# A change to a kernel

A Trainium2 kernel in Tile for eight cores. Each change is traced through the code before it is run; then its result is given, and at the end why.

## The inputs

From the reference program:

~~~python
kernel_name = 'mk_seq_preln_d2_jaxref_r8_4c7b14'
~~~

The reference program's inputs, by name, type and shape, before any split over the cores:

~~~text
L0_attn_z: bfloat16 [4, 1024, 128]
L0_attn_W_qkv: bfloat16 [384, 128]
L0_ffn_w_gate: bfloat16 [352, 128]
L0_ffn_w_up: bfloat16 [352, 128]
L0_ffn_w_down: bfloat16 [128, 352]
L1_attn_w_qkv: bfloat16 [384, 128]
L1_attn_w_out: bfloat16 [128, 128]
L1_attn_b_out: bfloat16 [128]
L1_ffn_router_w: bfloat16 [128, 8]
L1_ffn_w1: bfloat16 [8, 128, 512]
L1_ffn_w2: bfloat16 [8, 512, 128]
L1_ffn_bias: bfloat16 [1, 1, 128]
~~~

## The kernel

This version passes the check below. Parts that the changes do not touch are left out, as marked.

~~~python
import ml_dtypes
import numpy as np
import concourse.bass as bass
import concourse.tile as tile
from concourse import mybir
F32 = mybir.dt.float32
BF = mybir.dt.bfloat16
I32 = mybir.dt.int32
U32 = mybir.dt.uint32
AF = mybir.ActivationFunctionType
OP = mybir.AluOpType
AX = mybir.AxisListType
NPBF = ml_dtypes.bfloat16
SCALE = float(1.0 / np.sqrt(np.float32(8.0)))
EPS = 1e-5
SAFE = 76.0
GROUPS = [list(range(8))]
def input_shard_spec():
    return {"L0_attn_z": (("core_a", "core_b"), None, None)}
def _consts():
    ident = np.eye(128, dtype=np.float32)
    padp = np.zeros((128, 4, 144), np.float32)
# ... lines 23 to 27 left out
    e8 = np.zeros((128, 32), np.float32)
# ... lines 29 to 33 left out
    jmask = np.zeros((128, 2), np.float32)
# ... lines 35 to 39 left out
    io8 = np.tile(np.arange(8, dtype=np.float32)[None], (128, 1))
# ... lines 41 to 60 left out
def _masks():
    k = np.arange(128)[:, None]
    q = np.arange(128)[None]
    big = np.float32(-3e38)
    out = np.zeros((2, 128, 2, 128), np.float32)
    for par in range(2):
        out[par, :, 0] = np.where(k <= q, 0, big)
        out[par, :, 1] = np.where(k < q, 0, big) if par == 0 else np.where(k <= q, 0, big)
    return out.astype(NPBF)
# ... lines 70 to 74 left out
    one = np.ones((128, 128), np.float32)
# ... lines 76 to 87 left out
def kernel(tc: tile.TileContext, ins: dict, outs: list) -> None:
    nc = tc.nc
    PE, DVE, ACT, POOL, SP = nc.tensor, nc.vector, nc.scalar, nc.gpsimd, nc.sync
# ... lines 91 to 99 left out
    with ExitStack() as es:
        cp = es.enter_context(tc.tile_pool(name="cp", bufs=1))
        wk = es.enter_context(tc.tile_pool(name="wk", bufs=2))
        ep = es.enter_context(tc.tile_pool(name="ep", bufs=6))
        pp = es.enter_context(tc.tile_pool(name="pp", bufs=1, space=bass.MemoryType.PSUM))
        def ps_sc(name):
            return pp.tile([128, 2, 512], F32, tag="sc", bufs=3, name=name)
        def ps_av(name):
            return pp.tile([128, 512], F32, tag="av", bufs=1, name=name)
        def ps_ms(name):
            return pp.tile([128, 512], F32, tag="ms", bufs=1, name=name)
        ACT.preload_act_table_set("exp_and_others")
        z = ins["L0_attn_z"]
        x_all = cp.tile([128, 4, 2, 128], BF, name="x_all")
        zv = z[0].rearrange("(n p r) d -> r p n d", p=128, r=2)
        ident = cp.tile([128, 128], BF, name="ident")
        big = cp.tile([128, big_np.shape[1]], BF, name="big")
        small = cp.tile([128, small_np.shape[1]], F32, name="small")
        w0 = cp.tile([128, 3, 128], BF, name="w0")
# ... lines 119 to 125 left out
        ident = ident[:]
        padp = big[:, 0:576].rearrange("p (g c) -> p g c", g=4)
        e8 = big[:, 576:608]
# ... lines 129 to 131 left out
        jmask = small[:, 9:11]
# ... lines 133 to 141 left out
        wq_p = cp.tile([128, 4, 128], BF, name="wq_p")
        wk_p = cp.tile([128, 4, 128], BF, name="wk_p")
        mhalf = cp.tile([128, 4], F32, name="mhalf")
        e_t = cp.tile([128, 16], F32, name="e_t")
        vp0 = cp.tile([128, 2, 4, 16, 32], BF, tag="vp0", name="vp0")
        negm = cp.tile([128, 4, 512], BF, name="negm")
        def ln_stats(blocks):
            nb = len(blocks)
            st = wk.tile([128, nb, 6], F32, tag=f"st{nb}", name="st")
            mv = wk.tile([128, nb, 2], F32, tag=f"mv{nb}", name="mv")
            rs = wk.tile([128, 2, nb], F32, tag=f"rs{nb}", name="rs")
            for i, b in enumerate(blocks):
                DVE.bn_stats(out=st[:, i, :], in_=b)
            for i in range(nb):
                DVE.bn_aggr(out=mv[:, i, :], in_=st[:, i, :])
            POOL.tensor_scalar(out=rs[:, 0, :], in0=mv[:, :, 1], scalar1=EPS, scalar2=None, op0=OP.add)
            POOL.tensor_tensor(out=rs[:, 1, :], in0=rs[:, 0, :], in1=mhalf[:, 0:nb], op=OP.pow)
            return mv, rs
        def ln_apply(o, x, mv, rs, i):
            DVE.tensor_scalar(
                out=o, in0=x, scalar1=mv[:, i, 0:1], scalar2=rs[:, 1, i : i + 1], op0=OP.subtract, op1=OP.mult
            )
        last_q = [None]
        def fp4_steps(x, o, cols, tag, eng=DVE, eng2=None):
            eng2 = eng2 or eng
            nbk = cols // 16
            am = wk.tile([128, 2, nbk], F32, tag=tag + "am", name="am")
            s, inv = am[:, 0, :], am[:, 1, :]
            xb = x.rearrange("p (b k) -> p b k", k=16)
            DVE.tensor_reduce(out=s, in_=xb, axis=AX.X, op=OP.max, apply_absolute_value=True)
            DVE.tensor_scalar(out=s, in0=s, scalar1=1.0 / 6.0, scalar2=1e-12, op0=OP.mult, op1=OP.max)
            DVE.reciprocal(out=inv, in_=s)
            DVE.tensor_scalar(out=inv, in0=inv, scalar1=1.0 - 2.0**-22, scalar2=None, op0=OP.mult)
            v = wk.tile([128, cols], F32, tag=tag + "v", name="fv")
            m = wk.tile([128, cols], F32, tag=tag + "m", name="fm")
            vb = v[:].rearrange("p (b k) -> p b k", k=16)
            eng.tensor_tensor(out=vb, in0=xb, in1=inv.unsqueeze(2).to_broadcast([128, nbk, 16]), op=OP.mult)
            yield
            DVE.tensor_scalar(
                out=m[:].bitcast(I32), in0=v[:].bitcast(I32), scalar1=0x7F800000, scalar2=None, op0=OP.bitwise_and
            )
            DVE.tensor_scalar(out=m[:], in0=m[:], scalar1=1.0, scalar2=1.5 * 2.0**22, op0=OP.max, op1=OP.mult)
            eng.tensor_tensor(out=v[:], in0=v[:], in1=m[:], op=OP.add)
            eng2.tensor_tensor(out=v[:], in0=v[:], in1=m[:], op=OP.subtract)
            last_q[0] = eng2.tensor_tensor(
                out=o.rearrange("p (b k) -> p b k", k=16),
                in0=vb,
                in1=s.unsqueeze(2).to_broadcast([128, nbk, 16]),
                op=OP.mult,
            )
        def fp4(*a):
            for _ in fp4_steps(*a):
                pass
        z0 = cp.tile([128, 2, 4, 128], BF, name="z0")
        zT = cp.tile([128, 2, 512], BF, name="zT")
        zTo = cp.tile([128, 512], BF, name="zTo")
        k0 = [cp.tile([128, 2, 512], BF, tag=f"k_{g}", name=f"k0_{g}") for g in range(4)]
        q0 = [cp.tile([128, 2, 512], BF, tag=f"q_{g}", name=f"q0_{g}") for g in range(4)]
        wq_c = cp.tile([128, 128], BF, name="wq_c")
        wk_c = cp.tile([128, 128], BF, name="wk_c")
        wv_c = cp.tile([128, 128], BF, name="wv_c")
        def fill_w0():
            w0t = ps_ms("w0t")
            for c in range(3):
                PE.matmul(w0t[:, c * 128 : (c + 1) * 128], lhsT=w0[:, c, :], rhs=ident, start=True, stop=True)
            wc_v = w0t[:, 0:384].rearrange("p (h w d) -> p w h d", w=3, d=8)
            wp_v = w0t[:, 0:384].rearrange("p (j g w d) -> p w g j d", j=4, g=4, w=3)
            h8 = lambda t: t[:].rearrange("p (h d) -> p h d", d=8)
            p8 = lambda t: t[:].rearrange("p g (j r) -> p g j r", j=4)[:, :, :, 0:8]
            for g in range(4):
                ACT.copy(out=p8(wk_p)[:, g], in_=wp_v[:, 1, g])
                ACT.copy(out=p8(wq_p)[:, g], in_=wp_v[:, 0, g])
            ACT.copy(out=h8(wv_c), in_=wc_v[:, 2])
            ACT.copy(out=h8(wq_c), in_=wc_v[:, 0])
            ACT.copy(out=h8(wk_c), in_=wc_v[:, 1])
        def q_proj(gs, lo, hi, shift, alloc=ps_ms, first=False):
            qp = alloc("qp")
            w = hi - lo
            for i, g in enumerate(gs):
                PE.matmul(
                    qp[:, i * w : (i + 1) * w],
                    lhsT=wq_p[:, g, :],
                    rhs=zT[:, bass.ds(par_pe, 1), lo:hi] if first else zTo[:, lo:hi],
                    start=True,
                    stop=not shift,
                )
                if shift:
                    PE.matmul(
                        qp[:, i * w : (i + 1) * w], lhsT=ident, rhs=negm[:, g, lo:hi], start=False, stop=True
                    )
            for i, g in enumerate(gs):
                for jp in range(2):
                    DVE.tensor_scalar(
                        out=q0[g][:, jp, lo:hi],
                        in0=qp[:, i * w : (i + 1) * w],
                        scalar1=jmask[:, jp : jp + 1],
                        scalar2=None,
                        op0=OP.mult,
                    )
        def q_late():
            qp = ps_sc("qp")
            for g in range(1, 4):
                o = qp[:, g // 3, (g % 2 == 0) * 256 : (g % 2 == 0) * 256 + 256]
                PE.matmul(o, lhsT=wq_p[:, g, :], rhs=zTo[:, 256:512], start=True, stop=False)
                PE.matmul(o, lhsT=ident, rhs=negm[:, g, 256:512], start=False, stop=True)
            for g in range(1, 4):
                o = qp[:, g // 3, (g % 2 == 0) * 256 : (g % 2 == 0) * 256 + 256]
                for jp in range(2):
                    DVE.tensor_scalar(
                        out=q0[g][:, jp, 256:512], in0=o, scalar1=jmask[:, jp : jp + 1], scalar2=None, op0=OP.mult
                    )
        def k_proj(g, h, eng):
            lo, hi = h * 256, (h + 1) * 256
            kp = ps_ms("kp")
            for r in range(2):
                PE.matmul(
                    kp[:, r * 256 : (r + 1) * 256], lhsT=wk_p[:, g, :], rhs=zT[:, r, lo:hi], start=True, stop=True
                )
            kv = kp[:].rearrange("p (r c) -> p r c", r=2)
            if eng is ACT:
                ACT.activation(out=k0[g][:, :, lo:hi], in_=kv, func=AF.Identity, bias=onescol)
            else:
                return DVE.tensor_scalar(out=k0[g][:, :, lo:hi], in0=kv, scalar1=onescol, scalar2=None, op0=OP.add)
# ... lines 265 to 281 left out
        peak = cp.tile([128, 1], BF, name="peak")
        row = cp.tile([1, 96], F32, name="row")
        flagi = cp.tile([1, 1], I32, name="flagi")
        sqs = [None] * 3
        def score_squares(i):
            b = ps_ms("bk")
            if i < 2:
                PE.matmul(b[:], lhsT=wk_c[:], rhs=zT[:, i, :], start=True, stop=True)
            else:
                PE.matmul(b[:], lhsT=wq_c[:], rhs=zTo[:], start=True, stop=True)
            sqs[i] = wk.tile([128, 512], BF, tag="sq", bufs=3, name="sq")
            DVE.tensor_copy(out=sqs[i][:], in_=b[:])
            return POOL.tensor_tensor(out=sqs[i][:], in0=sqs[i][:], in1=sqs[i][:], op=OP.mult)
        def score_norms():
            nk = ps_ms("nk")
            for i in range(3):
                PE.matmul(
# ... lines 299 to 302 left out
                    stop=True,
                    tile_position=(0, 32 * i),
                    skip_group_check=True,
                )
            for i in range(3):
                DVE.tensor_reduce(
                    out=peak[32 * i : 32 * i + 16, :], in_=nk[32 * i : 32 * i + 16, :], axis=AX.X, op=OP.max
                )
        def score_flag():
            bs = ps_ms("bs")
            PE.matmul(bs[0:1, 0:128], lhsT=peak[:], rhs=ident, start=True, stop=True)
            DVE.tensor_copy(out=row[:], in_=bs[0:1, 0:96])
            DVE.tensor_tensor(out=row[:, 0:16], in0=row[:, 0:16], in1=row[:, 32:48], op=OP.max)
            DVE.tensor_tensor(out=row[:, 0:16], in0=row[:, 0:16], in1=row[:, 64:80], op=OP.mult)
            DVE.tensor_reduce(out=row[:, 16:17], in_=row[:, 0:16], axis=AX.X, op=OP.max)
            DVE.tensor_scalar(
                out=flagi[:], in0=row[:, 16:17], scalar1=(SAFE / SCALE) ** 2, scalar2=None, op0=OP.is_gt
            )
        def find_max():
            for g in range(4):
                q_proj([g], 0, 512, False)
                mx = wk.tile([128, 4, 128], BF, tag="mx_f", bufs=1, name="mx_f")
                DVE.memset(mx[:], 0.0)
                for n in range(4):
                    for j in range(4):
                        fs = ps_sc("fs")
                        for r in range(2):
                            PE.matmul(
                                fs[:, r, :],
                                lhsT=q0[g][32 * j : 32 * j + 32, j % 2, n * 128 : (n + 1) * 128],
                                rhs=k0[g][32 * j : 32 * j + 32, r, :],
                                start=True,
                                stop=True,
                                tile_position=(32 * j, 0),
                            )
                        DVE.tensor_reduce(
                            out=mx[:, n, 32 * j + 8 : 32 * j + 9], in_=fs[:], axis=AX.XY, op=OP.max, negate=True
                        )
                    ft = ps_ms("ft")
                    PE.matmul(ft[:, 0:128], lhsT=mx[:, n, :], rhs=ident, start=True, stop=True)
                    DVE.tensor_copy(out=negm[:, g, n * 128 : (n + 1) * 128], in_=ft[:, 0:128])
        pend = []
        def flush():
            while pend:
                pend.pop(0)()
        def pair(av, g, kt, qf, vt, parts, first, last, mask, after=None, into=None):
            cols = sum(p[3] for p in parts)
            es = []
            for jp in range(2):
                ps = ps_sc("s")
                c = 0
                for r, n, qlo, qn in parts:
                    for t in range(2):
                        PE.matmul(
                            ps[:, t, c : c + qn],
                            lhsT=kt[64 * t : 64 * t + 64, r, n * 128 : (n + 1) * 128],
                            rhs=qf(jp)[64 * t : 64 * t + 64, qlo : qlo + qn],
                            start=not mask or c == 0,
                            stop=not mask,
                            tile_position=(64 * t, 0),
                            skip_group_check=bool(mask),
                        )
                    c += qn
                if mask:
                    for t in range(2):
                        PE.matmul(
                            ps[:, t, :].rearrange("p (a c) -> p a c", a=2)[:, :, 0:128],
                            lhsT=ident,
                            rhs=msk[:, parts[0][0], :].unsqueeze(1).to_broadcast([128, 2, 128]),
                            start=False,
                            stop=True,
                            skip_group_check=True,
                        )
                e = into[jp] if into else ep.tile([128, 2, 512], BF, tag="e", name="e")
                ACT.activation(out=e[:, :, 0:cols], in_=ps[:, :, 0:cols], func=AF.Exp, scale=SCALE)
                es.append(e)
            flush()
            def weigh():
                c = 0
                for i, (r, n, qlo, qn) in enumerate(parts):
                    alo = qlo % 256
                    for t in range(2):
                        for jp in range(2):
                            j = jp + 2 * t
                            PE.matmul(
                                av[32 * j : 32 * j + 32, alo : alo + qn],
                                lhsT=e8 if vt is None else vt[:, r, n, 4 * j + g, :],
                                rhs=es[jp][:, t, c : c + qn],
                                start=first and i == 0,
                                stop=last and i == len(parts) - 1,
                                tile_position=(0, 32 * j),
                                skip_group_check=True,
                            )
                    c += qn
                if after is not None:
                    after()
            if into is None:
                pend.append(weigh)
            return es
        def finish(av, g, ys, part=None):
            if part is None:
                DVE.tensor_copy(out=ys[:, g, :], in_=av[:, 0:256])
            else:
                DVE.tensor_tensor(out=ys[:, g, :], in0=av[:, 0:256], in1=part, op=OP.add)
        def normalise(ys, out_t):
            ps = ps_ms("op")
            for b in range(2):
                for g in range(4):
                    PE.matmul(
                        ps[:, b * 144 : (b + 1) * 144],
                        lhsT=ys[:, g, b * 128 : (b + 1) * 128],
                        rhs=padp[:, g, :],
                        start=g == 0,
                        stop=g == 3,
                    )
            pv = ps[:, 0:288].rearrange("p (b c) -> p b c", b=2)
            rd = wk.tile([128, 2, 16], F32, tag="rd", name="rd")
            DVE.reciprocal(out=rd[:], in_=pv[:, :, 128:144])
            DVE.tensor_tensor(
                out=out_t[:].rearrange("p b (h d) -> p b h d", d=8),
                in0=pv[:, :, 0:128].rearrange("p b (h d) -> p b h d", d=8),
                in1=rd[:].unsqueeze(3).to_broadcast([128, 2, 16, 8]),
                op=OP.mult,
            )
        def l0_units(s, g, ys, alloc=ps_av):
            avs = []
            def one(n, into=None):
                if n == 0 and not avs:
                    avs.append(alloc("av"))
                av = avs[0]
                return pair(
                    av, g, k0[g], lambda jp: q0[g][:, jp, :], vp0,
                    [(r, n, s * 256, 256) for r in range(2)], n == 0, n == 3, False,
                    (lambda: finish(av, g, ys)) if n == 3 else None, into,
                )
            return [lambda into=None, n=n: one(n, into) for n in range(4)]
        def run(thunks, hooks=None, last=True):
            for i, t in enumerate(thunks):
                t()
                if hooks and i in hooks:
                    hooks[i]()
            if last:
                flush()
        def transpose2(x, tag):
            ps = ps_ms("tp")
            for b in range(2):
                PE.matmul(ps[:, b * 128 : (b + 1) * 128], lhsT=x[:, b, :], rhs=ident, start=True, stop=True)
            o = wk.tile([128, 256], BF, tag=tag, name="tps")
            DVE.tensor_copy(out=o[:], in_=ps[:, 0:256])
            return o
        hq = [cp.tile([128, 384], BF, name=f"hq{b}") for b in range(2)]
        wqz = cp.tile([128, 1152], BF, name="wqz")
        wgu = cp.tile([128, 2, 352], BF, name="wgu")
        wdt = cp.tile([128, 3, 128], BF, name="wdt")
        w1t = cp.tile([128, 3, 128], BF, name="w1t")
        w1x = cp.tile([128, 2, 128], BF, name="w1x")
        wot = cp.tile([128, 128], BF, name="wot")
        def quant_weights():
            qw = [
                fp4_steps(wall[:, lo:hi], wqz[:, lo:hi], hi - lo, "fh" if hi - lo == 352 else "fl", POOL)
                for lo, hi in ((0, 352), (352, 704), (704, 1056), (1056, 1120))
            ]
            for a, b in ((0, 1), (2, 3)):
                for _ in range(2):
                    next(qw[a], None)
                    yield
                    next(qw[b], None)
                    yield
        def turn_ffn():
            ps = ps_sc("wt")
            for i in range(2):
                for c in range(3):
                    PE.matmul(
                        ps[:, i, c * 128 : (c + 1) * 128],
                        lhsT=wqz[:, i * 384 + c * 128 : i * 384 + (c + 1) * 128],
                        rhs=ident,
                        start=True,
                        stop=True,
                    )
            DVE.tensor_copy(out=wgu[:], in_=ps[:, :, 0:352])
# ... lines 483 to 502 left out
        x2 = [cp.tile([128, 2, 128], F32, name=f"x2_{s}") for s in range(2)]
        z3T = [cp.tile([128, 256], BF, name=f"z3T_{s}") for s in range(2)]
        z3e = [cp.tile([128, 8, 256], BF, name=f"z3e_{s}") for s in range(2)]
        z3p = [cp.tile([128, 256], BF, name=f"z3p_{s}") for s in range(2)]
        kk = cp.tile([128, 2, 512], BF, name="kk")
        kr = cp.tile([128, 2, 512], BF, name="kr")
        qm = [[cp.tile([128, 1024], BF, name=f"qm_0{jp}") for jp in range(2)], None]
        qr = [[cp.tile([128, 1024], BF, name=f"qr_0{jp}") for jp in range(2)], None]
        def ffn(s, yn):
            x1 = cp.tile([128, 2, 128], F32, name=f"x1_{s}")
# ... lines 513 to 515 left out
            zf = wk.tile([128, 2, 128], F32, tag="zf", bufs=1, name="zf")
            for b in range(2):
                ln_apply(zf[:, b, :], x1[:, b, :], mv, rs, b)
            xq = wk.tile([128, 2, 128], BF, tag="xq", bufs=1, name="xq")
# ... lines 520 to 522 left out
            hT = wk.tile([128, 2, 3, 128], BF, tag="hT", bufs=1, name="hT")
            gus = []
            for b in range(2):
# ... lines 526 to 534 left out
                ex = wk.tile([128, 352], F32, tag="ex", name="ex")
                ACT.activation(out=ex[:], in_=gu[:, 0, 0:352], func=AF.Tanh, scale=0.5)
                gus.append((gu, ex))
            for b in range(2):
                gu, ex = gus[b]
                h = wk.tile([128, 352], F32, tag="h", name="h")
# ... lines 541 to 573 left out
            z3 = wk.tile([128, 2, 128], BF, tag="z3", bufs=1, name="z3")
# ... lines 575 to 587 left out
        def l1_proj(s, r, wide=False):
            if r:
                DVE.tensor_copy(out=z3p[s][:], in_=z3e[s][:, bass.ds(partner, 1), :])
            src = z3p[s] if r else z3T[s]
            cs = slice(s * 256, (s + 1) * 256)
            lo = 0 if r == 0 else 1
            C = rot[:, r, 0, cs]
            S = rot[:, r, 1, cs]
            def mms(p, w):
                for c in range(lo, 2):
                    PE.matmul(p[:, c * 256 : (c + 1) * 256], lhsT=w[:, c, :], rhs=src[:], start=True, stop=True)
            def vmm(v):
                for n in range(2):
                    PE.matmul(
                        v[:, n * 128 : (n + 1) * 128],
                        lhsT=src[:, n * 128 : (n + 1) * 128],
                        rhs=w1t[:, 2, :],
                        start=True,
                        stop=True,
                    )
            if wide:
                two = ps_sc("pw")
                a, b = two[:, 0, :], two[:, 1, :]
                v = two[:, 0, 0:256] if r else ps_ms("pv")[:]
                mms(a, w1t)
                mms(b, w1x)
                vmm(v)
            else:
                a = ps_ms("pa")[:]
                mms(a, w1t)
            DVE.tensor_copy(out=kk[:, r, cs], in_=a[:, 256:512])
            if r == 0:
                qa = wk.tile([128, 256], BF, tag="qa", name="qa")
                qb = wk.tile([128, 256], BF, tag="qb", name="qb")
                DVE.tensor_copy(out=qa[:], in_=a[:, 0:256])
            if not wide:
                b = ps_ms("pb")[:]
                mms(b, w1x)
            t1 = wk.tile([128, 2, 256], BF, tag="rt1", name="rt1")
            t2 = wk.tile([128, 2, 256], BF, tag="rt2", name="rt2")
            DVE.tensor_tensor(
                out=t2[:, lo:2, :],
                in0=b.rearrange("p (c t) -> p c t", c=2)[:, lo:2, :],
                in1=S.unsqueeze(1).to_broadcast([128, 2 - lo, 256]),
                op=OP.mult,
            )
            DVE.tensor_tensor(out=t1[:, 1, :], in0=kk[:, r, cs], in1=C, op=OP.mult)
            DVE.tensor_tensor(out=kr[:, r, cs], in0=t1[:, 1, :], in1=t2[:, 1, :], op=OP.add)
            if r == 0:
                DVE.tensor_tensor(out=t1[:, 0, :], in0=qa[:], in1=C, op=OP.mult)
                DVE.tensor_tensor(out=qb[:], in0=t1[:, 0, :], in1=t2[:, 0, :], op=OP.add)
                qsrc[s] = [qa, qb]
            if not wide:
                v = ps_ms("pv")[:]
                vmm(v)
            DVE.tensor_copy(
                out=vp1[:, r, 2 * s : 2 * s + 2, :, 0:8],
                in_=v[:, 0:256].rearrange("p (n h d) -> p n h d", n=2, d=8),
            )
        def l1_masks(s, g, eng):
            for dst, x in zip((qm[s], qr[s]), qsrc[s]):
                for jp in range(2):
                    i = 4 * jp + g
                    eng.tensor_scalar(
                        out=dst[jp][:, g * 256 : (g + 1) * 256],
                        in0=x[:],
                        scalar1=gmask[:, i : i + 1],
                        scalar2=None,
                        op0=OP.mult,
                    )
        def l1_units(s, g, todo, after, share=None):
            avs = []
            def one(i):
                if i == 0:
                    if share is None:
                        avs.append(ps_av("av")[:])
                    else:
                        if not share[0]:
                            share[0].append(share[2]("av"))
                        avs.append(share[0][0][:, share[1] * 256 : (share[1] + 1) * 256])
                av = avs[0]
                num, r, m = todo[i]
                diag = bool(num and m == s)
                parts = [(r, 2 * m, 0, 256), (r, 2 * m + 1, 128 if diag else 0, 128 if diag else 256)]
                qt = qr[s] if num else qm[s]
                pair(
                    av, g, kr if num else kk,
                    lambda jp: qt[jp][:, g * 256 : (g + 1) * 256],
                    vp1 if num else None, parts, i == 0 and (share is None or share[1] == 0), i == len(todo) - 1, diag,
                    (lambda: after(av, g)) if i == len(todo) - 1 else None,
                )
            return [lambda i=i: one(i) for i in range(len(todo))]
        fin = [cp.tile([128, 2, 128], BF, name=f"fin_{s}") for s in range(2)]
        fall = [cp.tile([128, 2, 8, 128], BF, name=f"fall_{s}") for s in range(2)]
        x3b = [cp.tile([128, 2, 128], F32, name=f"x3b_{s}") for s in range(2)]
        z4T = [None, None]
        oh = cp.tile([128, 4, 2, 8], BF, name="oh")
        pk = cp.tile([128, 4, 2], F32, name="pk")
        def post_attn(s, yn):
            yt = wk.tile([128, 2, 128], BF, tag="yt", bufs=1, name="yt")
# ... lines 688 to 690 left out
            yield
            ops = ps_ms("wo")
            for b in range(2):
                PE.matmul(
# ... lines 695 to 699 left out
                )
            ps = ops[:, 0:256].rearrange("p (b c) -> p b c", b=2)
            x3 = cp.tile([128, 2, 128], F32, name=f"x3_{s}")
            DVE.tensor_tensor(
                out=x3[:], in0=x2[s][:], in1=bo[:].unsqueeze(1).to_broadcast([128, 2, 128]), op=OP.add
            )
            DVE.tensor_tensor(out=x3[:], in0=ps, in1=x3[:], op=OP.add)
            DVE.tensor_tensor(
                out=x3b[s][:], in0=x3[:], in1=mb[:].unsqueeze(1).to_broadcast([128, 2, 128]), op=OP.add
            )
            mv, rs = ln_stats([x3[:, b, :] for b in range(2)])
            z4 = wk.tile([128, 2, 128], BF, tag="z4", bufs=1, name="z4")
# ... lines 712 to 725 left out
            lg = wk.tile([128, 2, 8], F32, tag="lg", name="lg")
            DVE.tensor_copy(out=lg[:], in_=lp[:, 0:16].rearrange("p (b e) -> p b e", b=2))
            v8 = wk.tile([128, 2, 8], F32, tag="v8", name="v8")
            ix = wk.tile([128, 2, 8], U32, tag="ix", name="ix")
            for b in range(2):
                DVE.max(out=v8[:, b, :], in_=lg[:, b, :])
                DVE.max_index(out=ix[:, b, :], in_max=v8[:, b, :], in_values=lg[:, b, :])
            ixf = wk.tile([128, 2, 8], F32, tag="ixf", name="ixf")
# ... lines 734 to 753 left out
            sm = wk.tile([128, 2], F32, tag="smx", name="smx")
            DVE.tensor_reduce(out=sm[:], in_=d8[:, 2 * s : 2 * s + 2, :], axis=AX.X, op=OP.add)
            DVE.reciprocal(out=sm[:], in_=sm[:])
            DVE.tensor_tensor(
                out=pk[:, 2 * s : 2 * s + 2, :],
                in0=d8[:, 2 * s : 2 * s + 2, 0:2],
                in1=sm[:].unsqueeze(2).to_broadcast([128, 2, 2]),
                op=OP.mult,
            )
        d8 = cp.tile([128, 4, 8], F32, name="d8")
        hTm = [[None] * 8, [None] * 8]
        def moe_up(s, e):
            ps = ps_sc("mu")
            for c in range(4):
                PE.matmul(
                    ps[:, c // 2, (c % 2) * 256 : (c % 2) * 256 + 256],
                    lhsT=w1s[:, e, c * 128 : (c + 1) * 128],
                    rhs=z4T[s][:],
                    start=True,
                    stop=True,
                )
            hT = cp.tile([128, 4, 256], BF, tag=f"k_{e}" if s == 0 and e < 4 else f"hm_{s}_{e}", name=f"hm_{s}_{e}")
            ACT.activation(out=hT[:], in_=ps[:].rearrange("p a (b t) -> p (a b) t", b=2), func=AF.Gelu_apprx_tanh)
            hTm[s][e] = hT
        def moe_down(s, c2, ps):
            for i in range(2):
                for b in range(2):
                    for c in range(4):
                        PE.matmul(
                            ps[:, (2 * i + b) * 128 : (2 * i + b + 1) * 128],
                            lhsT=hTm[s][2 * c2 + i][:, c, b * 128 : (b + 1) * 128],
                            rhs=w2s[:, 2 * c2 + i, c, :],
                            start=c == 0,
                            stop=c == 3,
                        )
            if s == 0:
                DVE.tensor_copy(out=both0[0][:, 2 * c2 : 2 * c2 + 2].rearrange("p e b d -> p (e b d)"), in_=ps)
                return
            for i in range(2):
                for b in range(2):
                    e = 2 * c2 + i
                    DVE.scalar_tensor_tensor(
                        out=fin[s][:, b, :] if e == 7 else x3b[s][:, b, :],
                        in0=ps[:, (2 * i + b) * 128 : (2 * i + b + 1) * 128],
                        scalar=gate[:, 2 * s + b, e : e + 1],
                        in1=x3b[s][:, b, :],
                        op0=OP.mult,
                        op1=OP.add,
                    )
        gate = cp.tile([128, 4, 8], F32, name="gate")
        both0 = []
        ohg = cp.tile([128, 8, 64], BF, name="ohg")
        ohf = oh[:].rearrange("p n k e -> p (n k e)")
        def gather_picks():
            with tc.collective(replica_groups=GROUPS, shared_outs=[ohg[:]], sems=1) as cc:
                (recv,) = cc.sems
                inc = cc.remote_dma_broadcast_einops(ohg[:], ohf, remote_sem=recv, repeat="R p f -> S p R f")
                cc.wait_inc(recv, inc, acquire=[ohg[:]])
        def gating():
# ... lines 813 to 822 left out
            pre = wk.tile([128, 4, 16], F32, tag="pre", bufs=1, name="pre")
# ... lines 824 to 832 left out
            kp_ = wk.tile([128, 4, 2, 8], F32, tag="kept", bufs=1, name="kept")
# ... lines 834 to 845 left out
        def spread_gate():
            POOL.tensor_tensor(
                out=both0[1][:, 1],
                in0=ident.unsqueeze(1).to_broadcast([128, 8, 128]),
                in1=gate[:, 1, :].unsqueeze(2).to_broadcast([128, 8, 128]),
                op=OP.mult,
            )
            for e in range(8):
                DVE.tensor_scalar(
                    out=both0[1][:, 0, e, :], in0=ident, scalar1=gate[:, 0, e : e + 1], scalar2=None, op0=OP.mult
                )
        def moe_weigh(acc):
            for b in range(2):
                for e in range(8):
                    PE.matmul(
                        acc[:, b * 128 : (b + 1) * 128],
                        lhsT=both0[1][:, b, e, :],
                        rhs=both0[0][:, e, b, :],
                        start=e == 0,
                        stop=e == 7,
                    )
        def store(s):
            with tc.collective(replica_groups=GROUPS, shared_outs=[fall[s][:]], sems=1) as cc:
                (recv,) = cc.sems
                inc = cc.remote_dma_broadcast_einops(
                    fall[s][:], fin[s][:], remote_sem=recv, repeat="R p n f -> S p n R f"
                )
                cc.wait_inc(recv, inc, acquire=[fall[s][:]])
            ov = out.rearrange("b (n p r) d -> n p b (r d)", p=128, r=2)
            for n in range(2):
                (ACT if s and n else SP).dma_start(
                    out=ov[2 * s + n], in_=fall[s][:, n].rearrange("p (b r) d -> p b (r d)", r=2)
                )
        def ys_tile():
            return wk.tile([128, 4, 256], BF, tag="yn", name="yn")
        ysw = ys_tile()
        EN = mybir.EngineType
        def vp0_fill(n):
            POOL.memset(vp0[:, :, n], 0.0)
            return POOL.memset(vp0[:, :, n, :, 8:9], 1.0)
        def blocks(h):
            return [(r, n) for r in range(2) for n in (2 * h, 2 * h + 1)]
        def normed(h, lns):
            zt = ps_sc("zt")
            for i, (r, n) in enumerate(blocks(h)):
                ln_apply(z0[:, r, n, :], x_all[:, n, r, :], *lns[h], i)
                PE.matmul(zt[:, r, (n % 2) * 128 : (n % 2 + 1) * 128], lhsT=z0[:, r, n, :], rhs=ident, start=True, stop=True)
            return zt
        with tc.manual_schedule(engines={EN.PE, EN.DVE, EN.Activation, EN.Pool}):
            POOL.memset(mhalf[:], -0.5)
            POOL.memset(wk_p[:], 0.0)
            POOL.memset(wq_p[:], 0.0)
            vp0_fill(0)
            lns = []
            for h in range(2):
                lns.append(ln_stats([x_all[:, n, r, :] for r, n in blocks(h)]))
            for n in range(1, 4):
                vp0_fill(n)
            POOL.memset(e_t[:], float(np.e))
            POOL.memset(peak[:], 0.0)
            a_pool = POOL.memset(negm[:], 0.0)
            fill_w0()
            zt = normed(0, lns)
            ACT.copy(out=zT[:, :, 0:256], in_=zt[:, :, 0:256])
            k_proj(0, 0, ACT)
            zt = normed(1, lns)
            q_proj([0], 0, 256, False, ps_av, True)
            us = [l0_units(0, g, ysw) for g in range(4)]
            us[0][0]()
            DVE.tensor_copy(out=zT[:, :, 256:512], in_=zt[:, :, 0:256])
            k_proj(0, 1, DVE)
            v_proj(0)
            us[0][1]()
            v_proj(1)
            DVE.tensor_copy(out=zTo[:], in_=zT[:, bass.ds(par_dve, 1), :])
            us[0][2]()
            a_dve = k_proj(1, 0, DVE)
            q_proj([1, 2], 0, 256, False)
            us[0][3]()
            k_proj(1, 1, DVE)
            us[1][0]()
        with tc.issue_after(a_dve.ins), tc.issue_after(a_pool.ins):
            x_own = cp.tile([128, 4, 128], BF, name="x_own")
            SP.dma_start(out=x_own[:], in_=zv[bass.ds(par_sp, 1)].rearrange("r p n d -> p (r n) d"))
            wall = cp.tile([128, 1120], BF, name="wall")
            vp1 = cp.tile([128, 2, 4, 16, 32], BF, tag="vp1", name="vp1")
# ... lines 932 to 941 left out
            wl1 = cp.tile([128, 3, 128], BF, name="wl1")
            SP.dma_start(out=wl1[:], in_=ins["L1_attn_w_qkv"].rearrange("(c p) d -> p c d", p=128))
            wo_n = cp.tile([128, 128], BF, name="wo_n")
            SP.dma_start(out=wo_n[:], in_=ins["L1_attn_w_out"][:, :])
            bo = cp.tile([128, 128], BF, name="bo")
            SP.dma_start(out=bo[:], in_=ins["L1_attn_b_out"][:].partition_broadcast(128))
            mb = cp.tile([128, 128], BF, name="mb")
            SP.dma_start(out=mb[:], in_=ins["L1_ffn_bias"].rearrange("a b d -> (a b d)").partition_broadcast(128))
            rot = cp.tile([128, 2, 2, 512], BF, name="rot")
            SP.dma_start(out=rot[:], in_=rot_d[bass.ds(par_sp, 1)].rearrange("o p r t c -> p (o r) t c"))
            msk = cp.tile([128, 2, 128], BF, name="msk")
            SP.dma_start(out=msk[:], in_=msk_d[bass.ds(par_sp, 1)].rearrange("o p r c -> p (o r) c"))
            rw = cp.tile([128, 8], BF, name="rw")
            SP.dma_start(out=rw[:], in_=ins["L1_ffn_router_w"][:, :])
            w1s = cp.tile([128, 8, 512], BF, name="w1s")
            w2s = cp.tile([128, 8, 4, 128], BF, name="w2s")
# ... lines 958 to 962 left out
            rkm = cp.tile([128, 3, 8, 128], BF, name="rkm")
            SP.dma_start(out=rkm[:], in_=rank_d[bass.ds(pid_sp, 1)].rearrange("o p t r c -> p (o t) r c"))
        with tc.manual_schedule(engines={EN.PE, EN.DVE, EN.Activation}):
            qw = quant_weights()
            k_proj(2, 0, DVE)
            next(qw)
            us[1][1]()
            k_proj(2, 1, DVE)
            next(qw)
            us[1][2]()
            score_squares(0)
            next(qw)
            us[1][3]()
            score_squares(1)
            next(qw)
            us[2][0]()
            score_squares(2)
            next(qw)
            us[2][1]()
            k_proj(3, 0, DVE)
            next(qw)
            us[2][2]()
            q_proj([3], 0, 256, False)
            next(qw)
            us[2][3]()
            score_norms()
            next(qw)
            us[3][0]()
            k_proj(3, 1, DVE)
            us[3][1]()
            score_flag()
            us[3][2]()
            q_proj([0], 256, 512, False)
            with tc.issue_after(last_q[0].ins):
                POOL.memset(vp1[:], 0.0)
            held = us[3][3]()
            unsafe = nc.values_load(flagi[0:1, 0:1], min_val=0, max_val=16)
            with tc.If(unsafe > 0):
                kept = pend[:]
                pend.clear()
                find_max()
                for g in range(4):
                    q_proj([g], 0, 256, True)
                q_proj([0], 256, 512, True)
                for g in range(3):
                    run(l0_units(0, g, ysw, ps_ms))
                run(us[3][0:3])
                us[3][3](held)
                pend[:] = kept
        flush()
        f = ffn(0, ysw)
        next(f)
        ysw = ys_tile()
        run(
            [t for g in range(4) for t in l0_units(1, g, ysw)],
            {1: q_late, 2: turn_ffn, 3: turn_rest, 5: lambda: next(f, None)},
        )
        l1_proj(0, 0)
        l1_masks(0, 0, DVE)
        for g in range(1, 4):
            l1_masks(0, g, POOL)
        l1_proj(0, 1)
        f = ffn(1, ysw)
        next(f)
        part = cp.tile([128, 4, 256], F32, name="part")
        def save(av, g):
            DVE.tensor_copy(out=part[:, g, :], in_=av[:, 0:256])
        run([t for g in range(4) for t in l1_units(0, g, [(0, 0, 0), (1, 0, 0), (0, 1, 0), (1, 1, 0)], save)], {8: lambda: next(f, None)}, False)
        qm[1] = [cp.tile([128, 1024], BF, tag=f"q_{jp}", name=f"qm_1{jp}") for jp in range(2)]
        qr[1] = [cp.tile([128, 1024], BF, tag=f"q_{2 + jp}", name=f"qr_1{jp}") for jp in range(2)]
        ysw = ys_tile()
        both = [[], []]
        us = [
            l1_units(0, g, [(0, 0, 1), (0, 1, 1)], lambda av, g: finish(av, g, ysw, part[:, g, :]), (both[g // 2], g % 2, (ps_av, ps_ms)[g // 2]))
            for g in range(4)
        ]
        with tc.manual_schedule(engines={EN.PE, EN.Activation}):
            l1_proj(1, 0, True)
            run([u[0] for u in us[0:2]], last=False)
            l1_proj(1, 1, True)
            run([u[0] for u in us[2:4]] + [u[1] for u in us])
        for g in range(4):
            l1_masks(1, g, POOL)
        for _ in post_attn(0, ysw):
            pass
        ysb = ys_tile()
        run([t for g in range(4) for t in l1_units(1, g, [(k, r, m) for r in range(2) for m in range(2) for k in range(2)], lambda av, g: finish(av, g, ysb))])
        ym = cp.tile([128, 2, 16, 128], BF, tag="vp0", name="ymoe")
        both0[:] = [ym[:, i].rearrange(p, **k) for i, (p, k) in enumerate((("p (e b) d -> p e b d", {"b": 2}), ("p (b e) d -> p b e d", {"b": 2})))]
        with tc.manual_schedule(engines={EN.PE, EN.DVE, EN.Activation}):
            f = post_attn(1, ysb)
            next(f)
# ... lines 1055 to 1066 left out
        gather_picks()
        with tc.manual_schedule(engines={EN.PE, EN.DVE, EN.Activation}):
            moe_down(0, 1, ps_av("md")[:])
            moe_up(0, 7)
# ... lines 1071 to 1097 left out
~~~

## The check

Each version is built for the chip and then run in the instruction-level simulator with its race detector on. The run must end, and the outputs must be finite and agree with the reference within bounds. A version can fail by a data race, a semaphore race, a deadlock, NaN or inf, wrong values, a read of memory that it has not written, or a refusal by the build. The simulator fills memory that was never written with NaN and refuses most reads of bytes that still belong to an earlier tile. Tile gives a tile its slot at its first write; tiles of one tag take their slots in the order in which the code first writes them, while other ready work may be reordered; a deadlock over slots is found when the kernel is built.

## Change 1, to the kernel above

~~~diff
--- before.py
+++ after.py
@@ -195,8 +195,10 @@
         z0 = cp.tile([128, 2, 4, 128], BF, name="z0")
         zT = cp.tile([128, 2, 512], BF, name="zT")
         zTo = cp.tile([128, 512], BF, name="zTo")
-        k0 = [cp.tile([128, 2, 512], BF, tag=f"k_{g}", name=f"k0_{g}") for g in range(4)]
-        q0 = [cp.tile([128, 2, 512], BF, tag=f"q_{g}", name=f"q0_{g}") for g in range(4)]
+        k0a = cp.tile([128, 4, 2, 512], BF, tag="kall", name="k0a")
+        k0 = [k0a[:, g] for g in range(4)]
+        q0a = cp.tile([128, 4, 2, 512], BF, tag="qall", name="q0a")
+        q0 = [q0a[:, g] for g in range(4)]
         wq_c = cp.tile([128, 128], BF, name="wq_c")
         wk_c = cp.tile([128, 128], BF, name="wk_c")
         wv_c = cp.tile([128, 128], BF, name="wv_c")
@@ -318,34 +320,11 @@
             DVE.tensor_scalar(
                 out=flagi[:], in0=row[:, 16:17], scalar1=(SAFE / SCALE) ** 2, scalar2=None, op0=OP.is_gt
             )
-        def find_max():
-            for g in range(4):
-                q_proj([g], 0, 512, False)
-                mx = wk.tile([128, 4, 128], BF, tag="mx_f", bufs=1, name="mx_f")
-                DVE.memset(mx[:], 0.0)
-                for n in range(4):
-                    for j in range(4):
-                        fs = ps_sc("fs")
-                        for r in range(2):
-                            PE.matmul(
-                                fs[:, r, :],
-                                lhsT=q0[g][32 * j : 32 * j + 32, j % 2, n * 128 : (n + 1) * 128],
-                                rhs=k0[g][32 * j : 32 * j + 32, r, :],
-                                start=True,
-                                stop=True,
-                                tile_position=(32 * j, 0),
-                            )
-                        DVE.tensor_reduce(
-                            out=mx[:, n, 32 * j + 8 : 32 * j + 9], in_=fs[:], axis=AX.XY, op=OP.max, negate=True
-                        )
-                    ft = ps_ms("ft")
-                    PE.matmul(ft[:, 0:128], lhsT=mx[:, n, :], rhs=ident, start=True, stop=True)
-                    DVE.tensor_copy(out=negm[:, g, n * 128 : (n + 1) * 128], in_=ft[:, 0:128])
         pend = []
         def flush():
             while pend:
                 pend.pop(0)()
-        def pair(av, g, kt, qf, vt, parts, first, last, mask, after=None, into=None):
+        def pair(av, kt, qf, vt, parts, first, last, mask, after=None, into=None):
             cols = sum(p[3] for p in parts)
             es = []
             for jp in range(2):
@@ -386,7 +365,7 @@
                             j = jp + 2 * t
                             PE.matmul(
                                 av[32 * j : 32 * j + 32, alo : alo + qn],
-                                lhsT=e8 if vt is None else vt[:, r, n, 4 * j + g, :],
+                                lhsT=e8 if vt is None else vt(r, n, j),
                                 rhs=es[jp][:, t, c : c + qn],
                                 start=first and i == 0,
                                 stop=last and i == len(parts) - 1,
@@ -424,6 +403,63 @@
                 in1=rd[:].unsqueeze(3).to_broadcast([128, 2, 16, 8]),
                 op=OP.mult,
             )
+        def redo(av, ys):
+            room = vp1[:].rearrange("p r n h c -> p (r n h c)")
+            kg = room[:, 0:1024].rearrange("p (r c) -> p r c", r=2)
+            qg = room[:, 1024:2048].rearrange("p (j c) -> p j c", j=2)
+            vg = room[:, 2048:3072].rearrange("p (r n j c) -> p r n j c", r=2, n=4, j=4)
+            nm = room[:, 3072:3584]
+            wg = room[:, 3584:3712]
+            mx = cp.tile([128, 4, 128], BF, name="mx")
+            with tc.For_i(0, 4) as g:
+                DVE.tensor_copy(out=kg, in_=k0a[:, bass.ds(g, 1)].rearrange("p o r c -> p (o r) c"))
+                DVE.tensor_copy(out=wg, in_=wq_p[:, bass.ds(g, 1)].rearrange("p o c -> p (o c)"))
+                for r in range(2):
+                    DVE.tensor_copy(
+                        out=vg[:, r],
+                        in_=vp0[:, r].rearrange("p n (j g) c -> p n j g c", g=4)[:, :, :, bass.ds(g, 1)].rearrange(
+                            "p n j o c -> p n (j o) c"
+                        ),
+                    )
+                DVE.memset(mx[:], 0.0)
+                def project(shift):
+                    qp = ps_ms("qp")
+                    PE.matmul(qp[:], lhsT=wg, rhs=zTo[:], start=True, stop=not shift)
+                    if shift:
+                        PE.matmul(qp[:], lhsT=ident, rhs=nm, start=False, stop=True)
+                    for jp in range(2):
+                        DVE.tensor_scalar(
+                            out=qg[:, jp], in0=qp[:], scalar1=jmask[:, jp : jp + 1], scalar2=None, op0=OP.mult
+                        )
+                project(False)
+                for n in range(4):
+                    for j in range(4):
+                        fs = ps_sc("fs")
+                        for r in range(2):
+                            PE.matmul(
+                                fs[:, r, :],
+                                lhsT=qg[32 * j : 32 * j + 32, j % 2, n * 128 : (n + 1) * 128],
+                                rhs=kg[32 * j : 32 * j + 32, r, :],
+                                start=True,
+                                stop=True,
+                                tile_position=(32 * j, 0),
+                            )
+                        DVE.tensor_reduce(
+                            out=mx[:, n, 32 * j + 8 : 32 * j + 9], in_=fs[:], axis=AX.XY, op=OP.max, negate=True
+                        )
+                    ft = ps_ms("ft")
+                    PE.matmul(ft[:, 0:128], lhsT=mx[:, n, :], rhs=ident, start=True, stop=True)
+                    DVE.tensor_copy(out=nm[:, n * 128 : (n + 1) * 128], in_=ft[:, 0:128])
+                project(True)
+                DVE.tensor_copy(out=negm[:, bass.ds(g, 1)].rearrange("p o c -> p (o c)"), in_=nm)
+                DVE.tensor_copy(out=q0a[:, bass.ds(g, 1)].rearrange("p o r c -> p (o r) c"), in_=qg)
+                for n in range(4):
+                    pair(
+                        av, kg, lambda jp: qg[:, jp, :], lambda r, n, j: vg[:, r, n, j, :],
+                        [(r, n, 0, 256) for r in range(2)], n == 0, n == 3, False,
+                    )
+                flush()
+                DVE.tensor_copy(out=ys[:, bass.ds(g, 1)].rearrange("p o c -> p (o c)"), in_=av[:, 0:256])
         def l0_units(s, g, ys, alloc=ps_av):
             avs = []
             def one(n, into=None):
@@ -431,11 +467,11 @@
                     avs.append(alloc("av"))
                 av = avs[0]
                 return pair(
-                    av, g, k0[g], lambda jp: q0[g][:, jp, :], vp0,
+                    av, k0[g], lambda jp: q0[g][:, jp, :], lambda r, n, j: vp0[:, r, n, 4 * j + g, :],
                     [(r, n, s * 256, 256) for r in range(2)], n == 0, n == 3, False,
                     (lambda: finish(av, g, ys)) if n == 3 else None, into,
                 )
-            return [lambda into=None, n=n: one(n, into) for n in range(4)]
+            return [lambda into=None, n=n: one(n, into) for n in range(4)], avs
         def run(thunks, hooks=None, last=True):
             for i, t in enumerate(thunks):
                 t()
@@ -671,9 +707,9 @@
                 parts = [(r, 2 * m, 0, 256), (r, 2 * m + 1, 128 if diag else 0, 128 if diag else 256)]
                 qt = qr[s] if num else qm[s]
                 pair(
-                    av, g, kr if num else kk,
+                    av, kr if num else kk,
                     lambda jp: qt[jp][:, g * 256 : (g + 1) * 256],
-                    vp1 if num else None, parts, i == 0 and (share is None or share[1] == 0), i == len(todo) - 1, diag,
+                    (lambda r, n, j: vp1[:, r, n, 4 * j + g, :]) if num else None, parts, i == 0 and (share is None or share[1] == 0), i == len(todo) - 1, diag,
                     (lambda: after(av, g)) if i == len(todo) - 1 else None,
                 )
             return [lambda i=i: one(i) for i in range(len(todo))]
@@ -762,6 +798,7 @@
             )
         d8 = cp.tile([128, 4, 8], F32, name="d8")
         hTm = [[None] * 8, [None] * 8]
+        hm4 = []
         def moe_up(s, e):
             ps = ps_sc("mu")
             for c in range(4):
@@ -772,8 +809,10 @@
                     start=True,
                     stop=True,
                 )
-            hT = cp.tile([128, 4, 256], BF, tag=f"k_{e}" if s == 0 and e < 4 else f"hm_{s}_{e}", name=f"hm_{s}_{e}")
-            ACT.activation(out=hT[:], in_=ps[:].rearrange("p a (b t) -> p (a b) t", b=2), func=AF.Gelu_apprx_tanh)
+            if s == 0 and e == 0:
+                hm4.append(cp.tile([128, 4, 4, 256], BF, tag="kall", name="hm_0"))
+            hT = hm4[0][:, e] if s == 0 and e < 4 else cp.tile([128, 4, 256], BF, name=f"hm_{s}_{e}")[:]
+            ACT.activation(out=hT, in_=ps[:].rearrange("p a (b t) -> p (a b) t", b=2), func=AF.Gelu_apprx_tanh)
             hTm[s][e] = hT
         def moe_down(s, c2, ps):
             for i in range(2):
@@ -910,7 +949,7 @@
             k_proj(0, 0, ACT)
             zt = normed(1, lns)
             q_proj([0], 0, 256, False, ps_av, True)
-            us = [l0_units(0, g, ysw) for g in range(4)]
+            us, avl = zip(*[l0_units(0, g, ysw) for g in range(4)])
             us[0][0]()
             DVE.tensor_copy(out=zT[:, :, 256:512], in_=zt[:, :, 0:256])
             k_proj(0, 1, DVE)
@@ -1000,21 +1039,17 @@
             with tc.If(unsafe > 0):
                 kept = pend[:]
                 pend.clear()
-                find_max()
-                for g in range(4):
-                    q_proj([g], 0, 256, True)
-                q_proj([0], 256, 512, True)
-                for g in range(3):
-                    run(l0_units(0, g, ysw, ps_ms))
-                run(us[3][0:3])
-                us[3][3](held)
+                redo(avl[3][0], ysw)
+                DVE.memset(vp1[:], 0.0)
+                for e in held:
+                    DVE.memset(e[:], 0.0)
                 pend[:] = kept
         flush()
         f = ffn(0, ysw)
         next(f)
         ysw = ys_tile()
         run(
-            [t for g in range(4) for t in l0_units(1, g, ysw)],
+            [t for g in range(4) for t in l0_units(1, g, ysw)[0]],
             {1: q_late, 2: turn_ffn, 3: turn_rest, 5: lambda: next(f, None)},
         )
         l1_proj(0, 0)
@@ -1028,8 +1063,9 @@
         def save(av, g):
             DVE.tensor_copy(out=part[:, g, :], in_=av[:, 0:256])
         run([t for g in range(4) for t in l1_units(0, g, [(0, 0, 0), (1, 0, 0), (0, 1, 0), (1, 1, 0)], save)], {8: lambda: next(f, None)}, False)
-        qm[1] = [cp.tile([128, 1024], BF, tag=f"q_{jp}", name=f"qm_1{jp}") for jp in range(2)]
-        qr[1] = [cp.tile([128, 1024], BF, tag=f"q_{2 + jp}", name=f"qr_1{jp}") for jp in range(2)]
+        qall = cp.tile([128, 4, 1024], BF, tag="qall", name="qall")
+        qm[1] = [qall[:, jp] for jp in range(2)]
+        qr[1] = [qall[:, 2 + jp] for jp in range(2)]
         ysw = ys_tile()
         both = [[], []]
         us = [
~~~

### Trace

1. Hunks in order.
- `k0a`, `q0a`: four K tiles and four Q tiles become one `[128,4,2,512]` BF tile each (tags `kall`, `qall`); `k0[g]`, `q0[g]` become views.
- `find_max` is removed with its wk tag `mx_f`; `pair` loses `g`.
- `weigh` calls `vt(r, n, j)`.
- `redo(av, ys)` is new: scratch inside `vp1`, cp tile `mx`, a `For_i(0, 4)`, PSUM tags `ms`, `sc` and the passed `av`.
- `l0_units` returns `(thunks, avs)`; `l1_units` passes a lambda for V.
- `hm4`: the first four `hT` share tag `kall`.
- `us, avl = zip(...)`; the `If` body calls `redo` and then zeroes `vp1` and `held`.
- `l0_units(1, g, ysw)[0]`; `qall` replaces four `q_{i}` tiles.

2. Space. Old K tiles take 2*512*2 = 2048 bytes each, four = 8192; `k0a` is 4*2*512*2 = 8192. `qall` second use is 4*1024*2 = 8192, equal to `q0a`. `hm_0` is 4*4*256*2 = 8192, equal to `kall`. `mx` is 4*128*2 = 1024, and `mx_f` of the same size is gone. PSUM stays 3*2 + 1 + 1 = 8 banks. No growth.

3. Views. `k0[g][:, :, lo:hi]`, `kt[64*t:64*t+64, r, ...]` and `q0[g][:, jp, lo:hi]` see `[128,2,512]` as before. `hTm[s][...][:, c, b*128:...]` now slices an AP `[128,4,256]`; the other branch ends in `[:]`, so both are APs. `qm[1][jp]` is `qall[:, jp]`, `[128,1024]`, and `dst[jp][:, g*256:(g+1)*256]` fits.

4. Could merged tags deadlock? `qall`'s second tile is first written by `l1_masks(1, g, POOL)`. All readers and writers of `q0a` come earlier in the code and need nothing from the new tile. `hm_0` is first written by `moe_up(0, 0)`, whose `k0a` readers ended with `l0_units(1, ...)`. `hm4[0]` exists only if `moe_up(0, 0)` precedes e = 1 to 3; those calls are in left-out lines, printed calls start at `moe_up(0, 7)`. No cycle appears.

5. Scratch layout. `vp1` has 2*4*16*32 = 4096 elements per partition. kg 0:1024, qg 1024:2048, vg 2048:3072 (2*4*4*32 = 1024), nm 3072:3584, wg 3584:3712. Disjoint and inside. `vp1` is assigned in `kernel` before `redo` is called, so the closure finds it. Its bytes are written by `POOL.memset(vp1[:], 0.0)` just before `held`.

6. Is scratch read before it is written? In trip g=0: kg, wg and vg are copied; `mx` is memset; the matmul of `project(False)` reads wg and zTo only, because `if shift` skips nm. Then the 16 (n, j) score tiles write `mx[:, n, 32*j+8]`, and each `ft` writes nm[n*128:(n+1)*128]. After n=3 all 512 columns of nm exist, and `project(True)` reads them. Every read follows a write in the same trip.

7. Indices. Old V is `vt[:, r, n, 4*j+g, :]`. `"p n (j g) c -> p n j g c", g=4` splits head as 4*j+g, and `bass.ds(g,1)` picks g. The result is n (stride 512), j (stride 128), c: three free dims, matching `vg[:, r]`. For g=2, j=3 the head is 14 on both sides. The later `(j o)` merges an inner dim of size 1; existing lines merge outer size-1 dims (`"r p n d -> p (r n) d"`), whose strides are also not chained. The element order is unambiguous; whether the builder accepts the inner form is not printed.

8. Engines. Register-addressed operands in the loop appear only on DVE copies in SBUF; PE reads fixed slices of `room`. `bass.ds(par_dve, 1)` already serves a DVE copy. PE operands are BF, outputs go to F32 PSUM of at most 512 columns, one bank. Row tiles: each (n, j) uses a fresh `fs`, and its two r matmuls use separate banks at one row position, so different row tiles do not share a live bank.

9. `av` and `pend`. `held = us[3][3]()` flushes n=2's weigh and leaves n=3's weigh pending. `kept` takes it and `pend` is empty. Then `redo` gets `avl[3][0]`, filled by `us[3][0]()` since `avs.append(alloc("av"))` runs when n is 0. The same `avs` list is returned, so it is not empty here.
Trip 0: n=0 queues a weigh; n=1, 2, 3 each flush the previous one; the explicit `flush()` issues n=3. The first part of n=0 has start=True per quadrant, so partial sums of the unshifted try are dropped. The Trainium skill's PSUM page gives that rule: a starting matmul overwrites and clears the bits of its bank and quadrants, and later ones accumulate.
The copy writes `ys[:, g]`. Trips 1, 2 repeat. Trip 3 leaves `av` with head group 3.

10. Does the kept weigh count n=3 twice? It has `first` False, so it adds. Its `es` are `held`, and `for e in held: DVE.memset(e[:], 0.0)` makes the addend zero. Then `finish` copies `av` to `ysw[:, 3]`, the same value. In the untaken branch `held` keeps its exp values. Both are correct.

11. Slots of tag `e`: 6, of which `held` keeps 2. n=0 takes two, n=1 takes two, then n=0's weigh is flushed and its two free up for n=2. At most 4 are needed beside `held`, total 6. It fits exactly, given free-pool allocation. The removed path had the same peak with 30 tiles traced.

12. State after the branch. q0a[:, g] receives all 512 shifted columns; before, g=0 got both halves and g=1..3 got the low half, with `q_late` rewriting 256:512 from `negm`. `negm[:, g]` is written from nm. `q_late` rewrites the same values. `vp1` returns to zero through `DVE.memset(vp1[:], 0.0)`, so columns 8..31, never written by `l1_proj`, stay 0 there.

13. If the branch is skipped, is a wait lost? `vp1` has an outside POOL writer and now a DVE writer inside `If`; `held` has an outside ACT writer and an inside DVE writer. If waits taken inside counted on the skipped path, PE's weigh could read `held` early. `negm` has precisely this shape already: POOL memset outside, DVE copy inside, PE read in `q_late`. Tile schedules the `If` as one unit and owns the semaphores, so these are ordered by the same mechanism.

14. The loop inside `If` under `manual_schedule`. The back edge drains, uses all-engine barriers and resets semaphores, so cross-trip reuse of kg, qg, nm, `mx` and `av` is ordered. `For_i(0, 4)` omits the step; no printed line shows its default. `mx` is created outside the loop and first written in it, memset whole each trip, so no stale data is read.

15. Call sites. `zip(*[...])` gives `us` as a tuple of lists, so `us[0][0]()` works. The run over s=1 takes `[0]`. `l1_units` still returns a list. Lambdas capture parameter `g`, fixed per call, so delayed weighs are right. `score_norms`, `v_proj` and others are partly left out and are not guessed at.

16. Weighing. No printed line yields a wrong value, an unwritten read or a slot cycle. The riskiest new access is the zeroed `held` read by the kept weigh across the `If`; it closes by `first` being False and by the `If` as one scheduled unit. Remaining risk is builder acceptance of the nested loop and the `(j o)` view. The forecast is a pass.

Verdict before the run: it passes the check (chance of passing: 73 in 100).

### Result

The version deadlocked.

~~~text
concourse.bass_interp.DeadlockException: Deadlock detected!
Tile e_913 (needed by I-804, BassTileLoopBlock from kernel.py::414) is waiting for a slot of tag 'e' (without tag= or offset=, a tile's tag is its name) of pool 'ep' (bufs=6); only 2 of that tag's slots are held (by e_771, e_778), but this control-flow block can't start until as many are free as its body uses.
If the tiles on a line above must be live at the same time, raise bufs= for their tag or give some of them another tag.
Core 0 deadlocked waiting for tile slot e_913 (space=SB, bytes=262144, tag=Some("e_ep_101")) in instruction I-804
Core 0, ins I-997, InstMemset from kernel.py::1043 deadlocked waiting for instruction I-834, InstMatmult from kernel.py::439 to complete in instruction I-997
Core 0, ins I-997, InstMemset from kernel.py::1043 deadlocked waiting for instruction I-960, InstMatmult from kernel.py::366 to complete in instruction I-997
Core 0, ins I-997, InstMemset from kernel.py::1043 deadlocked waiting for instruction I-872, InstMatmult from kernel.py::439 to complete in instruction I-997
Core 0, ins I-997, InstMemset from kernel.py::1043 deadlocked waiting for instruction I-910, InstMatmult from kernel.py::335 to complete in instruction I-997
Core 0, ins I-997, InstMemset from kernel.py::1043 deadlocked waiting for instruction I-822, InstMatmult from kernel.py::427 to complete in instruction I-997
Core 0, ins I-997, InstMemset from kernel.py::1043 deadlocked waiting for instruction I-948, InstMatmult from kernel.py::335 to complete in instruction I-997
Core 0, ins I-997, InstMemset from kernel.py::1043 deadlocked waiting for instruction I-986, InstMatmult from kernel.py::366 to complete in instruction I-997
Core 0, ins I-997, InstMemset from concourse/ke
~~~

## Trying a fix

The loop block I-804 cannot start for want of slots of tag `e`: only `e_771` and `e_778` hold slots, the two tiles of `held`. The kept weigh and the memsets of `held` use them after the loop, so neither can be freed first. Step 11 counts four live tiles plus two, but the block must find free at the start all the slots its body uses. Its four `pair` calls make eight `e` tiles; four free slots are too few, so the body likely claims all six. The change's `For_i` set this off. The memset I-997 waits for loop matmuls and is a consequence; the message is cut there. The loop needs score storage without new slots. `held` is discarded in this arm, so it can serve, provided each weigh precedes the next overwrite.

~~~diff
--- before.py
+++ after.py
@@ -376,6 +376,5 @@
                 if after is not None:
                     after()
-            if into is None:
-                pend.append(weigh)
+            pend.append(weigh)
             return es
         def finish(av, g, ys, part=None):
@@ -404,5 +403,5 @@
                 op=OP.mult,
             )
-        def redo(av, ys):
+        def redo(av, ys, held):
             room = vp1[:].rearrange("p r n h c -> p (r n h c)")
             kg = room[:, 0:1024].rearrange("p (r c) -> p r c", r=2)
@@ -457,7 +456,7 @@
                     pair(
                         av, kg, lambda jp: qg[:, jp, :], lambda r, n, j: vg[:, r, n, j, :],
-                        [(r, n, 0, 256) for r in range(2)], n == 0, n == 3, False,
-                    )
-                flush()
+                        [(r, n, 0, 256) for r in range(2)], n == 0, n == 3, False, None, held,
+                    )
+                    flush()
                 DVE.tensor_copy(out=ys[:, bass.ds(g, 1)].rearrange("p o c -> p (o c)"), in_=av[:, 0:256])
         def l0_units(s, g, ys, alloc=ps_av):
@@ -1040,5 +1039,5 @@
                 kept = pend[:]
                 pend.clear()
-                redo(avl[3][0], ysw)
+                redo(avl[3][0], ysw, held)
                 DVE.memset(vp1[:], 0.0)
                 for e in held:
~~~

The loop now makes no `e` tile, so the two occupied slots cannot block it, and no space is added. `pair` queues its weigh even with `into`, and the flush after each `pair` puts that weigh before the next overwrite of `held`. The later memsets still make the kept addend zero. Tags `sc` and `ms` have no holder that must outlive the loop. The remaining risk is a hidden fault of the nested loop: dynamic views, outer tiles or races. Chance of passing: 77 in 100.

The patched version passed the check.

The pass confirms that the loop starts once its body takes no new `e` slot. It does not show how many slots the body claimed, nor whether the run took the branch; the patched version was not run on a chip. The patch cures the fault for the check and keeps the change. In `redo` alone, the scores of one block are no longer issued before the weigh of the block before it; both run on TensorE. Scratch of another tag, four tiles deep, might keep the old order if SBUF has the room; that was not tried.

## Why change 1 failed

The deciding rule comes from the message: a control-flow block cannot start until as many slots of a tag are free as its body uses. How many this body needs is not printed; it must exceed the four that were free.

Before the change the same two tiles were live, but the recomputation was unrolled Python with no `For_i`. The `If` around it is a control-flow block too, and its 30 `e` tiles did not stop it, so a block's need is not simply the number of tiles that its code names. It is inferred that its `e` tiles could take slots in turn as earlier weighs freed them.

On a chip. The build stops while the instructions are being ordered, so no program exists and nothing reaches a chip.

The trace in hindsight. Step 11 went wrong: "At most 4 are needed beside `held`, total 6. It fits exactly, given free-pool allocation." Its peak of 4 follows from the printed order of exps and weighs. It assumed that a loop body takes slots one by one, as straight code does.

The step also leaned on the removed path's 30 traced tiles. That count is right (24 from `for g in range(3)`, 6 from `us[3][0:3]`), but that path had no loop block inside the `If`; its last call `us[3][3](held)` took no new tile.

Before the run, the printed code showed 8 e tiles named in the body, `bufs=6`, and two tiles live from before the loop to after it. That left no reserve for any stricter rule. Step 16's claim that no printed line yields "a slot cycle" falls with step 11. The patched version needs no such reserve, since its loop writes its scores into `held`.

To carry over. When code that allocates from a rotating tag moves into a `For_i`, compare the slots of that tag that the body may use with the slots not held by tiles that live across the loop, since the block waits for its slots before it starts. The body may name more tiles than the tag has slots: the loop that passed names 24 `sc` tiles on 3 slots. The risk arises when a tile of the same tag that the body does not use must live across the loop, as `held` did, and the slots left are fewer than the body uses.
